# A change to a kernel

A Trainium2 kernel in Tile. Each change is traced through the code before it is run; then its result is given, and at the end why.

## The inputs

From the reference program:

~~~python
kernel_name = 'mk_conv_attn_hybrid_d2_conv_nhwc128_90e233'
def setup_inputs(seed: int = 0):
    np.random.seed(seed)
    _w = jnp.asarray
    def _rec_inputs():
        import jax
        import jax.numpy as jnp
        _gk = jax.random.key(seed)
        x = -0.0005207 + 1.001 * jax.random.normal(jax.random.fold_in(_gk, 1), (4, 32, 128, 128), jnp.float32)
        return x
    x = _rec_inputs()
    def _L0_conv_setup():
        import jax, jax.numpy as jnp
        import numpy as np
        R = 2
        key = jax.random.key(seed)
        k1, k2 = jax.random.split(key)
        x = jax.random.normal(k1, (4, 32, 128, 128), dtype=jnp.float32)
        gamma = jax.random.normal(k2, (1,), dtype=jnp.float32)
        return {'x': x, 'gamma': gamma}
    _L0_conv_all = _L0_conv_setup()
    _L0_conv_in = {k: v for k, v in _L0_conv_all.items() if k in ('gamma', )}
    del _L0_conv_all
    def _L1_attn_setup():
        import jax, jax.numpy as jnp
        import numpy as np
        B, N, D = (8, 8192, 128)
        H, KQ = (8, 64)
        key = jax.random.key(seed)
        k1, k2, k3, k4 = jax.random.split(key, 4)
        std = 0.02
        x = jax.random.normal(k1, (B, N, D), dtype=jnp.float32)
        Wk = jax.random.normal(k2, (H, KQ, D), dtype=jnp.float32) * std
        Wq = jax.random.normal(k3, (H, KQ, D), dtype=jnp.float32) * std
        Wv = jax.random.normal(k4, (H, D, D), dtype=jnp.float32) * std
        return {'x': x, 'Wk': Wk, 'Wq': Wq, 'Wv': Wv}
    _L1_attn_all = _L1_attn_setup()
    _L1_attn_in = {k: v for k, v in _L1_attn_all.items() if k in ('Wk', 'Wq', 'Wv', )}
    del _L1_attn_all
    def _L1_ffn_setup():
        import jax, jax.numpy as jnp
        import numpy as np
        B, N, D, C, E, K = (8, 8192, 128, 128, 8, 2)
        key = jax.random.key(seed)
        k0, k1, k2 = jax.random.split(key, 3)
        x = jax.random.normal(k0, (B, N, D), dtype=jnp.float32)
        router_w = jax.random.normal(k1, (D, E), dtype=jnp.float32) * 0.05
        router_b = jnp.zeros((E,), dtype=jnp.float32)
        expert_w = jax.random.normal(k2, (E, D, C), dtype=jnp.float32) * (1.0 / np.sqrt(D))
        expert_b = jnp.zeros((E, C), dtype=jnp.float32)
        return {'x': x, 'router_w': router_w, 'router_b': router_b, 'expert_w': expert_w, 'expert_b': expert_b}
    _L1_ffn_all = _L1_ffn_setup()
    _L1_ffn_in = {k: v for k, v in _L1_ffn_all.items() if k in ('router_w', 'router_b', 'expert_w', 'expert_b', )}
    del _L1_ffn_all
    return {
        "x": x,
        "L0_conv_gamma": _L0_conv_in["gamma"],
        "L1_attn_Wk": _L1_attn_in["Wk"],
        "L1_attn_Wq": _L1_attn_in["Wq"],
        "L1_attn_Wv": _L1_attn_in["Wv"],
        "L1_ffn_router_w": _L1_ffn_in["router_w"],
        "L1_ffn_router_b": _L1_ffn_in["router_b"],
        "L1_ffn_expert_w": _L1_ffn_in["expert_w"],
        "L1_ffn_expert_b": _L1_ffn_in["expert_b"],
    }
~~~

## The kernel

This version passes the check below.

~~~python
from contextlib import ExitStack
from functools import partial
import concourse.bass as bass
import concourse.tile as tile
from concourse import mybir
from concourse.bass import ts
from concourse.masks import make_identity
from concourse._compat import with_exitstack
F32 = mybir.dt.float32
BF16 = mybir.dt.bfloat16
AF = mybir.ActivationFunctionType
ALU = mybir.AluOpType
AX = mybir.AxisListType
PSUM = bass.MemoryType.PSUM
@with_exitstack
def kernel_body(
    ctx: ExitStack,
    tc: tile.TileContext,
    x: bass.AP,
    gamma: bass.AP,
    wk: bass.AP,
    wq: bass.AP,
    wv: bass.AP,
    router_w: bass.AP,
    router_b: bass.AP,
    expert_w: bass.AP,
    expert_b: bass.AP,
    out: bass.AP,
):
    nc = tc.nc
    P = 128
    B, C, H, W = x.shape
    N = (H // 2) * (W // 2)
    NB = N // P
    CH = 512
    NCH = N // CH
    NJ = CH // P
    HW2 = W // 2
    KT = 32
    S = 32
    NH, KQ, D = wk.shape
    E = router_w.shape[1]
    const = ctx.enter_context(tc.tile_pool(name="const", bufs=1))
    xin = ctx.enter_context(tc.tile_pool(name="xin", bufs=2))
    qpool = ctx.enter_context(tc.tile_pool(name="qpool", bufs=5))
    npool = ctx.enter_context(tc.tile_pool(name="npool", bufs=11))
    big1 = ctx.enter_context(tc.tile_pool(name="big1", bufs=1))
    opool = ctx.enter_context(tc.tile_pool(name="opool", bufs=NCH + 2))
    ppool = ctx.enter_context(tc.tile_pool(name="ppool", bufs=6))
    fpool = ctx.enter_context(tc.tile_pool(name="fpool", bufs=2))
    gpool = ctx.enter_context(tc.tile_pool(name="gpool", bufs=3))
    work = ctx.enter_context(tc.tile_pool(name="work", bufs=2))
    stat = ctx.enter_context(tc.tile_pool(name="stat", bufs=2))
    ps_e = ctx.enter_context(tc.tile_pool(name="ps_e", bufs=2, space=PSUM))
    ps_o = ctx.enter_context(tc.tile_pool(name="ps_o", bufs=1, space=PSUM))
    ps_g = ctx.enter_context(tc.tile_pool(name="ps_g", bufs=1, space=PSUM))
    ps_t = ctx.enter_context(tc.tile_pool(name="ps_t", bufs=2, space=PSUM))
    ps_y = ctx.enter_context(tc.tile_pool(name="ps_y", bufs=2, space=PSUM))
    def psum_t(name):
        return ps_t.tile([P, CH], F32, tag="pt", name=name)
    ident = const.tile([P, P], F32, tag="ident", name="ident")
    make_identity(nc, ident)
    neg_half = const.tile([P, 1], F32, tag="neg_half", name="neg_half")
    nc.gpsimd.memset(neg_half, -0.5)
    rank = const.tile([P, 1, E], F32, tag="rank", name="rank")
    for e in range(E):
        nc.gpsimd.memset(rank[:, :, e : e + 1], float(E - e))
    gam = const.tile([P, 1], F32, tag="gam", name="gam")
    rw_sb = const.tile([P, E], F32, tag="rw", name="rw_sb")
    rb_sb = const.tile([P, 1, E], F32, tag="rb", name="rb_sb")
    ew_sb = const.tile([P, E, D], F32, tag="ew", name="ew_sb")
    ebd = const.tile([P, 4, D], F32, tag="eb", name="ebd")
    nc.vector.memset(ebd, 0.0)
    at_sb = const.tile([P, NH, D], F32, tag="at", name="at_sb")
    wvx = const.tile([P, NH, D + E], F32, tag="wvx", name="wvx")
    matx = const.tile([P, D + 2 * E], F32, tag="matx", name="matx")
    srw = const.tile([P, 1, E], F32, tag="srw", name="srw")
    def pow_neg_half(dst, src):
        nc.gpsimd.tensor_tensor(dst, src, neg_half.to_broadcast(list(src.shape)), ALU.pow)
    def load_weights():
        nc.scalar.dma_start(gam, gamma.partition_broadcast(P))
        nc.scalar.dma_start(rb_sb[:, 0, :], router_b.partition_broadcast(P))
        nc.scalar.dma_start(rw_sb, router_w)
        for j in range(4):
            nc.scalar.dma_start(ebd[E * j : E * j + E, j, :], expert_b)
        nc.scalar.dma_start(ew_sb, expert_w.rearrange("e d c -> d e c"))
    def setup_weights():
        raw = big1.tile([P, 3, NH, D], F32, tag="xn", name="raw_w")
        wk_sb, wq_sb, wv_sb = raw[:KQ, 0], raw[:KQ, 1], raw[:, 2]
        nc.scalar.dma_start(wk_sb, wk.rearrange("h k d -> k h d"))
        nc.scalar.dma_start(wq_sb, wq.rearrange("h k d -> k h d"))
        nc.scalar.dma_start(wv_sb, wv.rearrange("h e d -> e h d"))
        yield
        for g in range(NH // 4):
            pa = psum_t(f"pa_{g}")
            pv = psum_t(f"pv_{g}")
            for j in range(4):
                h = 4 * g + j
                nc.tensor.matmul(pa[:, ts(j, D)], wk_sb[:, h, :], wq_sb[:, h, :], start=True, stop=True)
                nc.tensor.transpose(pv[:, ts(j, D)], wv_sb[:, h, :], ident)
            nc.vector.tensor_copy(at_sb[:, 4 * g : 4 * g + 4, :], pa.rearrange("p (h d) -> p h d", d=D))
            nc.vector.tensor_copy(wvx[:, 4 * g : 4 * g + 4, :D], pv.rearrange("p (h d) -> p h d", d=D))
            yield
        pw = psum_t("pw")
        for h in range(NH):
            nc.tensor.matmul(pw[:, ts(h, E)], wv_sb[:, h, :], rw_sb, start=True, stop=True)
        ones = work.tile([P, P], F32, tag="gT", name="ones")
        nc.vector.memset(ones, 1.0)
        nc.tensor.matmul(pw[:, ts(NH, E)], ones, rw_sb, start=True, stop=True)
        nc.vector.tensor_copy(wvx[:, :, D:], pw[:, : NH * E].rearrange("p (h e) -> p h e", e=E))
        nc.vector.tensor_copy(srw[:, 0, :], pw[:, ts(NH, E)])
        nc.vector.tensor_copy(matx[:, D + E :], rw_sb)
        yield
    def tokens(ap, b):
        return ap[b].rearrange("c (s k r) w -> s r c k w", s=2, r=2)
    def load_tokens(dst, b, k0, nk):
        src = tokens(x, b)
        for s in range(2):
            for r1 in range(2):
                p0 = s * 64 + r1 * 32
                nc.sync.dma_start(dst[p0 : p0 + 32], src[s, r1, :, k0 : k0 + nk, :])
    def prep(b, kc, st):
        xx = xin.tile([P, 8, HW2, 2], F32, tag="xx", name=f"xx_{b}_{kc}")
        load_tokens(xx.rearrange("p k w r -> p k (w r)"), b, 8 * kc, 8)
        qT = qpool.tile([P, 2, NJ, P], F32, tag="qT", name=f"qT_{b}_{kc}")
        st.setdefault("qT", {})[2 * kc] = qT[:, 0]
        st["qT"][2 * kc + 1] = qT[:, 1]
        yield
        for g in range(2):
            pt = psum_t(f"ptq_{b}_{kc}_{g}")
            for jj in range(2):
                for r2 in range(2):
                    k = 4 * g + 2 * jj
                    nc.tensor.transpose(
                        pt[:, ts(2 * jj + r2, P)], xx[:, k : k + 2, :, r2].rearrange("p k w -> p (k w)"), ident
                    )
            nc.vector.tensor_copy(
                qT[:, :, 2 * g : 2 * g + 2, :].rearrange("p s j (r c) -> p (j r) s c", c=64),
                pt.rearrange("p (m s c) -> p m s c", s=2, c=64),
            )
            yield
        ss = stat.tile([P, 2 * NJ], F32, tag="ss", name=f"ss_{b}_{kc}")
        for s in range(2):
            sq = work.tile([P, NJ, P], F32, tag="sq", name=f"sq_{b}_{kc}_{s}", bufs=1)
            nc.vector.tensor_tensor(sq, qT[:, s], qT[:, s], ALU.mult)
            nc.vector.tensor_reduce(ss[:, ts(s, NJ)], sq, AX.X, ALU.add)
            yield
        rn = stat.tile([P, 2 * NJ, 1], F32, tag="rn", name=f"rn_{b}_{kc}")
        pow_neg_half(rn[:, :, 0], ss)
        yield
        for s in range(2):
            qs = work.tile([P, NJ, P], F32, tag="qs", name=f"qs_{b}_{kc}_{s}", bufs=2)
            nc.vector.tensor_tensor(qs, qT[:, s], rn[:, ts(s, NJ)].to_broadcast([P, NJ, P]), ALU.mult)
            pt = psum_t(f"ptn_{b}_{kc}_{s}")
            for j in range(NJ):
                nc.tensor.transpose(pt[:, ts(j, P)], qs[:, j, :], ident)
            qn = npool.tile([P, CH], F32, tag="qn", name=f"qn_{b}_{2 * kc + s}")
            nc.scalar.activation(qn, pt, AF.Copy)
            st.setdefault("qn", {})[2 * kc + s] = qn
            yield
    late = []
    clock = [0]
    LAG = 4
    def transposed_share(b, st, i, jc, G):
        pg = ps_g.tile([P, CH], F32, tag="pg", name=f"pg_{b}_{i}_{jc}")
        for ib in range(NJ):
            nc.tensor.matmul(
                pg.rearrange("p (a f) -> p a f", a=4), st["qT"][i][:, ib, :], G[:, :, ib],
                start=(ib == 0), stop=(ib == NJ - 1),
            )
            junk = work.tile([P, 4, P], BF16, tag="junk", name=f"junk_{b}_{i}_{jc}_{ib}")
            nc.scalar.activation(
                junk, G[:, :, ib], AF.Copy, accum_out=st["sums"][:, NJ * i + ib, jc : jc + 1]
            )
            if ib == NJ - 1:
                o = st["o"][jc].rearrange("p (j a c) -> p a j c", a=4, c=S)
                nc.vector.tensor_tensor(o, o, pg.rearrange("p (a j c) -> p a j c", a=4, c=S), ALU.add)
            yield "done" if ib == NJ - 1 else None
    def attend(b, st):
        qT, qn = st.setdefault("qT", {}), st.setdefault("qn", {})
        st["sums"] = sums = stat.tile([P, NB, NCH + 1], F32, tag="sums", name=f"sums_{b}")
        nc.gpsimd.memset(sums[:, :, NCH:], 0.0)
        st["o"] = []
        for i in range(NCH):
            po = ps_o.tile([P, CH], F32, tag="po", name=f"po_{b}_{i}")
            ending = b == B - 1 and i == NCH - 1
            order = list(range(i)) + [i] if ending else [i] + list(range(i))
            pend, given = [], []
            count = [0]
            total = NJ * (i + 1) + NJ - 1
            def values(w, blk, lo, hi, i=i, po=po, count=count, total=total):
                count[0] += 1
                nc.tensor.matmul(
                    po[:, lo:hi], qT[blk // NJ][:, blk % NJ, :], w, start=(count[0] == 1), stop=(count[0] == total)
                )
            def flush(pend=pend):
                while pend:
                    pend.pop(0)()
            for jc in order:
                if jc < i:
                    F = fpool.tile([P, 4, NJ, NJ, S], F32, tag="F", name=f"F_{b}_{i}_{jc}")
                    Fb = F.rearrange("p q ib j c -> p ib q j c")
                else:
                    pts = [psum_t(f"ptd_{b}_{i}_0"), psum_t(f"ptd_{b}_{i}_1")]
                    below = {1: pts[0][:, 3 * P :], 2: pts[1][:, : 2 * P], 3: pts[0][:, : 3 * P]}
                for j in range(NJ):
                    t = NJ * jc + j
                    c0 = 0 if jc < i else P * j
                    pe = ps_e.tile([P, CH], F32, tag="pe", name=f"pe_{b}_{i}_{t}")
                    nc.tensor.matmul(pe[:, c0:], qn[jc][:, ts(j, P)], qn[i][:, c0:], start=True, stop=True)
                    pr = ppool.tile([P, CH], F32, tag="pr", name=f"pr_{b}_{i}_{t}")
                    nc.scalar.activation(pr[:, c0:], pe[:, c0:], AF.Exp, accum_out=sums[:, t, i : i + 1])
                    flush()
                    if j == 1:
                        pend.extend(given)
                        given.clear()
                    pend.append(partial(values, pr[:, c0:], t, c0, CH))
                    if jc < i:
                        nc.vector.transpose(Fb[:, :, :, j, :], pr)
                    for ib in range(j + 1, NJ) if jc == i else ():
                        pend.append(partial(nc.tensor.transpose, below[ib][:, ts(j, P)], pr[:, ts(ib, P)], ident))
                    clock[0] += 1
                    if late and late[0][0] <= clock[0]:
                        if next(late[0][1], "done") == "done":
                            late.pop(0)
                    yield
                if jc < i:
                    G = gpool.tile([P, 4, NJ, P], F32, tag="G", name=f"G_{b}_{i}_{jc}")
                    for a in range(4):
                        for q in range(4):
                            nc.sync.dma_start(
                                G[ts(q, S), a].rearrange("p ib f -> p (ib f)"),
                                F[ts(a, S), q].rearrange("p ib j c -> p (ib j c)"),
                            )
                    late.append((clock[0] + LAG, transposed_share(b, st, i, jc, G)))
                else:
                    gd = [ppool.tile([P, CH], F32, tag="pr", name=f"gd_{b}_{i}_{n}") for n in range(2)]
                    held = {1: gd[1][:, 3 * P :], 2: gd[0][:, : 2 * P], 3: gd[1][:, : 3 * P]}
                    for ib in (2, 3, 1):
                        w = held[ib]
                        nc.scalar.activation(
                            w, below[ib], AF.Copy, accum_out=sums[:, NJ * i + ib, NCH:]
                        )
                        given.append(partial(values, w, NJ * i + ib, 0, P * ib))
            pend.extend(given)
            flush()
            o = opool.tile([P, CH], F32, tag="o", name=f"o_{b}_{i}")
            nc.vector.tensor_copy(o, po)
            st["o"].append(o)
    def finish_late():
        while late:
            for _ in late.pop(0)[1]:
                pass
    def layer1(b, st, alone):
        T = big1.tile([P, KT, D], F32, tag="T", name=f"T_{b}")
        xn = big1.tile([P, KT, D], F32, tag="xn", name=f"xn_{b}")
        turn = [0]
        def psum_s(name):
            turn[0] += 1
            if alone and turn[0] % 4 == 1:
                return ps_o.tile([P, CH], F32, tag="po", name=name)
            if alone and turn[0] % 4 == 3:
                return ps_g.tile([P, CH], F32, tag="pg", name=name)
            return psum_t(name)
        def psum_y(name):
            turn[0] += 1
            if alone and turn[0] % 2:
                return ps_e.tile([P, CH], F32, tag="pe", name=name)
            return ps_y.tile([P, CH], F32, tag="py", name=name)
        load_tokens(T, b, 0, KT)
        yield
        den = stat.tile([P, NB], F32, tag="den", name=f"den_{b}")
        nc.vector.tensor_reduce(den, st["sums"], AX.X, ALU.add)
        rd = stat.tile([P, NB], F32, tag="rd", name=f"rd_{b}")
        nc.vector.reciprocal(rd, den)
        nc.vector.tensor_scalar(rd, rd, gam, None, ALU.mult)
        yield
        rsa, nba, sda = (stat.tile([P, KT, 1], F32, tag=nm, name=f"{nm}_{b}", bufs=1) for nm in ("rsa", "nba", "sda"))
        rsf, nbf = (stat.tile([P, KT, 1], F32, tag=nm, name=f"{nm}_{b}", bufs=1) for nm in ("rsf", "nbf"))
        def row_stats(nm, u, rs_all, nb_all):
            rs, nb = rs_all[:, ts(u, 8)], nb_all[:, ts(u, 8)]
            bs = stat.tile([P, 8, 6], F32, tag="bs", name=f"bs_{nm}_{u}")
            for j in range(8):
                nc.vector.bn_stats(bs[:, j, :], T[:, 8 * u + j, :])
                if j == 3:
                    yield
            sv = stat.tile([P, 8, 2], F32, tag="sv", name=f"sv_{nm}_{u}")
            nc.vector.tensor_tensor(sv, bs[:, :, 1:3], bs[:, :, 4:6], ALU.add)
            dm = stat.tile([P, 8, 1], F32, tag="dm", name=f"dm_{nm}_{u}")
            nc.vector.tensor_tensor(dm, bs[:, :, 1:2], bs[:, :, 4:5], ALU.subtract)
            nc.vector.scalar_tensor_tensor(dm, dm, 32.0, dm, ALU.mult, ALU.mult)
            nc.vector.tensor_tensor(dm, dm, sv[:, :, 1:2], ALU.add)
            nc.vector.tensor_scalar(dm, dm, 1.0 / D, 1e-5, ALU.mult, ALU.add)
            pow_neg_half(rs[:, :, 0], dm[:, :, 0])
            nc.vector.scalar_tensor_tensor(nb, sv[:, :, 0:1], -0.5, rs, ALU.mult, ALU.mult)
        def normalise(dst, k, rs, nb):
            nc.scalar.activation(dst, T[:, k, :], AF.Identity, scale=rs[:, k, :], bias=nb[:, k, :])
        keep = {}
        pgram = ps_y.tile([P, CH], F32, tag="py", name=f"pgram_{b}")
        def divide(kc):
            df = work.tile([P, 8, HW2, 2], F32, tag="wide", name=f"df_{b}_{kc}")
            for s in range(2):
                ch = 2 * kc + s
                pb = psum_s(f"pbd_{b}_{ch}")
                for j in range(NJ):
                    blk = NJ * ch + j
                    nc.tensor.transpose(pb[:, ts(j, P)], rd[:, blk : blk + 1].to_broadcast([P, P]), ident)
                o = st["o"][ch]
                for r2 in range(2):
                    rows = slice(r2 * 64, r2 * 64 + 64)
                    nc.vector.tensor_tensor(
                        df[s * 64 : s * 64 + 64, :, :, r2],
                        o[rows].rearrange("p (k w) -> p k w", w=HW2),
                        pb[rows].rearrange("p (k w) -> p k w", w=HW2),
                        ALU.mult,
                    )
                if s == 1:
                    tk = T[:, ts(kc, 8), :]
                    nc.gpsimd.tensor_tensor(tk, tk, df.rearrange("p k w r -> p k (w r)"), ALU.add)
                yield
        def transpose_rows(g):
            pt = psum_s(f"ptx_{b}_{g}")
            for j in range(4):
                nc.tensor.transpose(pt[:, ts(j, P)], xn[:, 4 * g + j, :], ident)
            if alone:
                if g % 4 == 0:
                    keep["G"] = gpool.tile([P, 4, 4, P], F32, tag="G", name=f"xnT_{b}_{g}")
                xnT = keep["G"][:, g % 4].rearrange("p j t -> p (j t)")
            else:
                xnT = work.tile([P, CH], F32, tag="grp", name=f"xnT_{b}_{g}", bufs=3)
            nc.scalar.activation(xnT, pt, AF.Copy)
            keep[g] = xnT
        def gram_rows(u):
            for k in range(8 * u, 8 * u + 8):
                nc.tensor.matmul(pgram[:, :D], xn[:, k, :], xn[:, k, :], start=(k == 0), stop=(k == KT - 1))
        for kc in range(6):
            if kc < 4:
                yield from divide(kc)
            if 1 <= kc < 5:
                yield from row_stats(f"a{b}", kc - 1, rsa, nba)
                yield
                for k in range(8 * kc - 8, 8 * kc):
                    normalise(xn[:, k, :], k, rsa, nba)
                yield
            if 2 <= kc:
                gram_rows(kc - 2)
                yield
                if alone:
                    transpose_rows(2 * kc - 4)
                    transpose_rows(2 * kc - 3)
        gram = work.tile([P, D], F32, tag="gram", name=f"gram_{b}", bufs=1)
        nc.vector.tensor_copy(gram, pgram[:, :D])
        yield
        gv = work.tile([P, NH, D + E], F32, tag="wide", name=f"gv_{b}")
        for h0 in range(0, NH, 3):
            nh = min(3, NH - h0)
            py = ps_y.tile([P, CH], F32, tag="py", name=f"pgv_{b}_{h0}")
            res = py[:, : nh * (D + E)]
            nc.tensor.matmul(res, gram, wvx[:, h0 : h0 + nh].rearrange("p h e -> p (h e)"), start=True, stop=True)
            dst = gv[:, h0 : h0 + nh].rearrange("p h e -> p (h e)")
            if h0 == 3:
                nc.scalar.activation(dst, res, AF.Copy)
            else:
                nc.vector.tensor_copy(dst, res)
            yield
        nc.vector.reciprocal(sda, rsa)
        pm = psum_s(f"pm_{b}")
        for h in range(NH):
            nc.tensor.matmul(pm[:, : D + E], at_sb[:, h, :], gv[:, h, :], start=(h == 0), stop=(h == NH - 1))
        nc.vector.tensor_copy(matx[:, : D + E], pm[:, : D + E])
        yield
        lg = stat.tile([P, KT, E], F32, tag="lg", name=f"lg_{b}", bufs=1)
        gate = stat.tile([P, KT + 12, E], F32, tag="gate", name=f"gate_{b}", bufs=1)
        nc.gpsimd.memset(gate[:, KT:, :], 0.0)
        normed = {}
        def attention_rows(u):
            la = stat.tile([P, 8, 2 * E], F32, tag="la", name=f"la_{b}_{u}")
            for j0 in range(0, 8, 3):
                nj = min(3, 8 - j0)
                pa = psum_s(f"pat_{b}_{u}_{j0}")
                for j in range(j0, j0 + nj):
                    k = 8 * u + j
                    nc.tensor.matmul(
                        pa[:, ts(j - j0, D + 2 * E)], keep[k // 4][:, ts(k % 4, P)], matx, start=True, stop=True
                    )
                pr = pa[:, : nj * (D + 2 * E)].rearrange("p (j d) -> p j d", d=D + 2 * E)
                tg = T[:, 8 * u + j0 : 8 * u + j0 + nj, :]
                nc.vector.tensor_tensor(tg, tg, pr[:, :, :D], ALU.add)
                nc.vector.tensor_copy(la[:, j0 : j0 + nj, :], pr[:, :, D:])
                yield
            return la
        def norm_rows(g):
            xg = work.tile([P, 4, D], F32, tag="grp", name=f"xg_{b}_{g}", bufs=3)
            for j in range(4):
                normalise(xg[:, j, :], 4 * g + j, rsf, nbf)
            normed[g] = xg
        def expert_rows(g):
            pt = psum_s(f"ptf_{b}_{g}")
            for j in range(4):
                nc.tensor.transpose(pt[:, ts(j, P)], normed[g][:, j, :], ident)
            nc.scalar.activation(xn[:, ts(g, 4), :], pt.rearrange("p (j t) -> p j t", t=P), AF.Copy)
        def router_rows(u, la):
            sh = [P, 8, E]
            rows = ts(u, 8)
            w1, w2 = (stat.tile(sh, F32, tag=nm, name=f"{nm}_{b}_{u}", bufs=1) for nm in ("lw1", "lw2"))
            nc.vector.tensor_tensor(w1, nba[:, rows].to_broadcast(sh), srw.to_broadcast(sh), ALU.mult)
            nc.vector.tensor_tensor(w1, la[:, :, E:], w1, ALU.subtract)
            nc.vector.tensor_tensor(w1, w1, sda[:, rows].to_broadcast(sh), ALU.mult)
            nc.vector.tensor_tensor(w1, w1, la[:, :, :E], ALU.add)
            nc.vector.tensor_tensor(w2, nbf[:, rows].to_broadcast(sh), srw.to_broadcast(sh), ALU.mult)
            nc.vector.tensor_tensor(w2, w2, rb_sb.to_broadcast(sh), ALU.add)
            nc.vector.tensor_tensor(w1, w1, rsf[:, rows].to_broadcast(sh), ALU.mult)
            nc.vector.tensor_tensor(lg[:, rows], w1, w2, ALU.add)
        def route(h):
            sh = [P, KT // 2, E]
            rows = slice(h * KT // 2, (h + 1) * KT // 2)
            mx, ms, dn = (stat.tile([P, KT // 2, 1], F32, tag=nm, name=f"{nm}_{b}_{h}") for nm in ("mx", "ms", "dn"))
            pr, o1, o2 = (stat.tile(sh, F32, tag=nm, name=f"{nm}_{b}_{h}", bufs=1) for nm in ("prob", "oh1", "oh2"))
            v = lg[:, rows]
            nc.vector.tensor_reduce(mx, v, AX.X, ALU.max)
            nc.vector.tensor_tensor(pr, v, mx.to_broadcast(sh), ALU.subtract)
            nc.scalar.activation(pr, pr, AF.Exp)
            yield
            nc.vector.scalar_tensor_tensor(o1, pr, 1.0, rank.to_broadcast(sh), ALU.is_equal, ALU.mult)
            nc.vector.tensor_reduce(ms, o1, AX.X, ALU.max)
            nc.vector.tensor_tensor(o1, o1, ms.to_broadcast(sh), ALU.is_equal)
            nc.vector.scalar_tensor_tensor(pr, o1, -2.0, pr, ALU.mult, ALU.add)
            yield
            nc.vector.tensor_reduce(mx, pr, AX.X, ALU.max)
            nc.vector.tensor_tensor(o2, pr, mx.to_broadcast(sh), ALU.is_equal)
            nc.vector.tensor_tensor(o2, o2, rank.to_broadcast(sh), ALU.mult)
            nc.vector.tensor_reduce(ms, o2, AX.X, ALU.max)
            yield
            nc.vector.tensor_tensor(o2, o2, ms.to_broadcast(sh), ALU.is_equal)
            nc.vector.tensor_scalar(dn, mx, 1.0, None, ALU.add)
            nc.vector.reciprocal(dn, dn)
            nc.vector.tensor_tensor(o2, o2, mx.to_broadcast(sh), ALU.mult)
            nc.vector.tensor_tensor(o1, o1, o2, ALU.add)
            nc.vector.tensor_tensor(gate[:, rows], o1, dn.to_broadcast(sh), ALU.mult)
            yield
        for u in range(6):
            for g in (2 * u, 2 * u + 1):
                if u < 4 and not alone:
                    transpose_rows(g)
                    yield
            if 0 <= u - 1 < 4:
                la = yield from attention_rows(u - 1)
                yield from row_stats(f"f{b}", u - 1, rsf, nbf)
                yield
                router_rows(u - 1, la)
                yield
            for g in (2 * u - 4, 2 * u - 3):
                if 0 <= u - 2 < 4:
                    norm_rows(g)
                    expert_rows(g)
                    yield
            if u in (2, 4):
                yield from route(u // 2 - 1)
        dst = tokens(out, b)
        for g in range(KT // 4):
            pt = psum_s(f"ptg_{b}_{g}")
            nc.tensor.transpose(pt[:, :P], gate[:, 4 * g : 4 * g + 16, :].rearrange("p j e -> p (j e)"), ident)
            gT = work.tile([P, P], F32, tag="gT", name=f"gT_{b}_{g}", bufs=2)
            nc.vector.tensor_copy(gT, pt[:, :P])
            pb = psum_s(f"pbe_{b}_{g}")
            nc.tensor.matmul(pb, gT, ebd.rearrange("p j c -> p (j c)"), start=True, stop=True)
            acc = work.tile([P, 4, D], F32, tag="acc", name=f"acc_{b}_{g}", bufs=2)
            nc.vector.tensor_tensor(acc, T[:, ts(g, 4), :], pb.rearrange("p (j c) -> p j c", c=D), ALU.add)
            yield
            for jj in range(2):
                tmp = work.tile([P, 2, 4, D], F32, tag="wide", name=f"tmp_{b}_{g}_{jj}")
                for jk in range(2):
                    j = 2 * jj + jk
                    k = 4 * g + j
                    py = psum_y(f"py_{b}_{k}_0")
                    nc.tensor.matmul(py, xn[:, k, :], ew_sb[:, 0:4, :], start=True, stop=True)
                    for e in range(4):
                        nc.vector.scalar_tensor_tensor(
                            acc[:, j, :], py[:, ts(e, D)], gate[:, k, e : e + 1], acc[:, j, :], ALU.mult, ALU.add
                        )
                    yield
                    py = psum_y(f"py_{b}_{k}_1")
                    nc.tensor.matmul(py, xn[:, k, :], ew_sb[:, 4:8, :], start=True, stop=True)
                    for e in range(4):
                        nc.scalar.activation(
                            tmp[:, jk, e, :], py[:, ts(e, D)], AF.Copy, scale=gate[:, k, 4 + e : 5 + e]
                        )
                    yield
                nc.gpsimd.tensor_tensor(tmp[:, :, 0:2], tmp[:, :, 0:2], tmp[:, :, 2:4], ALU.add)
                nc.gpsimd.tensor_tensor(tmp[:, :, 0], tmp[:, :, 0], tmp[:, :, 1], ALU.add)
                rows = acc[:, 2 * jj : 2 * jj + 2, :]
                nc.gpsimd.tensor_tensor(rows, rows, tmp[:, :, 0], ALU.add)
            for s in range(2):
                for r1 in range(2):
                    p0 = s * 64 + r1 * 32
                    nc.sync.dma_start(dst[s, r1, :, ts(g, 4), :], acc[p0 : p0 + 32])
    states = [{} for _ in range(B)]
    STEPS = NJ * NCH * (NCH + 1) // 2
    LAST = STEPS - NJ * NCH
    SIDE = 152
    first = prep(0, 0, states[0])
    next(first)
    load_weights()
    for _ in first:
        pass
    for b in range(B):
        streams = []
        if b == 0:
            for kc, begin, end in ((1, 0, 8), (2, 10, 26), (3, 30, 60)):
                streams.append((prep(0, kc, states[0]), begin, end, 9))
            streams.append((setup_weights(), 60, 70, 3))
        else:
            p = states[b - 1]
            work_left = layer1(b - 1, p, False)
            streams.append((work_left, 9, 138, SIDE))
        if b + 1 < B:
            for kc, at in enumerate((96, 121, 128, 134)):
                streams.append((prep(b + 1, kc, states[b + 1]), at, at + 9, 9))
        done = [0] * len(streams)
        for t, _ in enumerate(attend(b, states[b])):
            for n, (steps, begin, end, count) in enumerate(streams):
                while t >= begin and done[n] * (end - begin) < (t + 1 - begin) * count:
                    next(steps, None)
                    done[n] += 1
        for steps, *_ in streams:
            for _ in steps:
                pass
    finish_late()
    last = states[B - 1]
    for _ in layer1(B - 1, last, True):
        pass
_INS = [
    "x",
    "L0_conv_gamma",
    "L1_attn_Wk",
    "L1_attn_Wq",
    "L1_attn_Wv",
    "L1_ffn_router_w",
    "L1_ffn_router_b",
    "L1_ffn_expert_w",
    "L1_ffn_expert_b",
]
_OUTS = [((4, 32, 128, 128), "float32")]
def kernel(**inputs):
    import numpy as _np
    import concourse.bacc as _bacc
    import concourse.tile as _tile
    from concourse import mybir as _mybir
    from concourse.bass_utils import run_bass_kernel_spmd as _run
    nc = _bacc.Bacc("TRN2", target_bir_lowering=False, num_devices=1)
    arrays, args = {}, []
    for name in _INS:
        a = _np.ascontiguousarray(inputs[name])
        arrays[f"in_{name}_dram"] = a
        args.append(nc.dram_tensor(f"in_{name}_dram", a.shape, _mybir.dt.from_np(a.dtype), kind="ExternalInput").ap())
    for i, (shape, dtype) in enumerate(_OUTS):
        dt = _mybir.dt.from_np(_np.dtype(dtype))
        args.append(nc.dram_tensor(f"out_{i}_dram", shape, dt, kind="ExternalOutput").ap())
    with _tile.TileContext(nc) as tc:
        kernel_body(tc, *args)
    r = _run(nc, [arrays], core_ids=[0])
    got = tuple(r.results[0][f"out_{i}_dram"] for i in range(len(_OUTS)))
    return got[0]
~~~

## The check

Each version is built for the chip and then run in the instruction-level simulator with its race detector on. The run must end, and the outputs must be finite and agree with the reference within bounds. A version can fail by a data race, a semaphore race, a deadlock, NaN or inf, wrong values, a read of memory that it has not written, or a refusal by the build. The simulator fills memory that was never written with NaN and refuses most reads of bytes that still belong to an earlier tile. Tile gives a tile its slot at its first write; tiles of one tag take their slots in the order in which the code first writes them, while other ready work may be reordered; a deadlock over slots is found when the kernel is built. The race detector takes semaphore waits and drains, with what follows from them, as order. Queue order serves between TensorE's matmuls and transposes, except in the row-tile case below; on another engine it does not order a compute instruction's write after an earlier compute instruction's read, whatever the distance. It also counts as data races, when nothing orders them, two engines on one PSUM bank and 32-partition quadrant, reads included; two matmuls from different row tiles of one tiling mode into one bank and quadrant; and two Pool instructions in which different Q7 cores both read or both write the same 16 partitions, the cores being counted from each operand's start partition. A wait on an engine's compute instruction covers its earlier compute instructions. Most reads of SBUF or PSUM bytes last written under another tensor's name are refused, padding included.

## Change 1, to the kernel above

~~~diff
--- before.py
+++ after.py
@@ -160,7 +160,7 @@
             yield
     late = []
     clock = [0]
-    LAG = 4
+    LAG = 56
     def transposed_share(b, st, i, jc, G):
         pg = ps_g.tile([P, CH], F32, tag="pg", name=f"pg_{b}_{i}_{jc}")
         for ib in range(NJ):
@@ -175,6 +175,7 @@
             if ib == NJ - 1:
                 o = st["o"][jc].rearrange("p (j a c) -> p a j c", a=4, c=S)
                 nc.vector.tensor_tensor(o, o, pg.rearrange("p (a j c) -> p a j c", a=4, c=S), ALU.add)
+                st["due"] -= 1
             yield "done" if ib == NJ - 1 else None
     def attend(b, st):
         qT, qn = st.setdefault("qT", {}), st.setdefault("qn", {})
@@ -219,8 +220,9 @@
                         nc.vector.transpose(Fb[:, :, :, j, :], pr)
                     for ib in range(j + 1, NJ) if jc == i else ():
                         pend.append(partial(nc.tensor.transpose, below[ib][:, ts(j, P)], pr[:, ts(ib, P)], ident))
-                    clock[0] += 1
+                    clock[0] += 2 * (CH - c0) // P
                     if late and late[0][0] <= clock[0]:
+                        clock[0] += NJ
                         if next(late[0][1], "done") == "done":
                             late.pop(0)
                     yield
@@ -233,6 +235,7 @@
                                 F[ts(a, S), q].rearrange("p ib j c -> p (ib j c)"),
                             )
                     late.append((clock[0] + LAG, transposed_share(b, st, i, jc, G)))
+                    st["due"] = st.get("due", 0) + 1
                 else:
                     gd = [ppool.tile([P, CH], F32, tag="pr", name=f"gd_{b}_{i}_{n}") for n in range(2)]
                     held = {1: gd[1][:, 3 * P :], 2: gd[0][:, : 2 * P], 3: gd[1][:, : 3 * P]}
@@ -269,6 +272,7 @@
             return ps_y.tile([P, CH], F32, tag="py", name=name)
         load_tokens(T, b, 0, KT)
         yield
+        assert st["due"] == 0
         den = stat.tile([P, NB], F32, tag="den", name=f"den_{b}")
         nc.vector.tensor_reduce(den, st["sums"], AX.X, ALU.add)
         rd = stat.tile([P, NB], F32, tag="rd", name=f"rd_{b}")
@@ -497,7 +501,8 @@
     states = [{} for _ in range(B)]
     STEPS = NJ * NCH * (NCH + 1) // 2
     LAST = STEPS - NJ * NCH
-    SIDE = 152
+    SIDE = 166
+    BEGIN = 14
     first = prep(0, 0, states[0])
     next(first)
     load_weights()
@@ -512,9 +517,9 @@
         else:
             p = states[b - 1]
             work_left = layer1(b - 1, p, False)
-            streams.append((work_left, 9, 138, SIDE))
+            streams.append((work_left, BEGIN, 140, SIDE))
         if b + 1 < B:
-            for kc, at in enumerate((96, 121, 128, 134)):
+            for kc, at in enumerate((96, 124, 131, 137)):
                 streams.append((prep(b + 1, kc, states[b + 1]), at, at + 9, 9))
         done = [0] * len(streams)
         for t, _ in enumerate(attend(b, states[b])):
~~~

### Trace

**Step 1. The hunks.**
- `LAG = 56`: the distance added to `clock[0]` when a share enters `late`. It decides how long a `G` tile (tag "G", 3 slots) and `qT[i]` stay live.
- `st["due"] -= 1`: a Python counter, at the last `ib` of a share.
- `clock[0] += 2 * (CH - c0) // P`, and `+= NJ` for each share step: the clock's units.
- `st["due"] = st.get("due", 0) + 1`: at the append.
- `assert st["due"] == 0`: in `layer1`, at the second `next`, before `den` reads `sums`.
- `SIDE = 166`, `BEGIN = 14`, end 140: emission rate of `layer1` (pt, py, o, T, xn slots).
- prep starts 96, 124, 131, 137: xx, qT, qn, pt slots.

No instruction, operand or tile shape changes; only emission order does.

**Step 2. Constants.** x is (4, 32, 128, 128), so N = 4096, NCH = 8, NJ = 4, STEPS = 144. Row `i` starts at step 0, 4, 12, 24, 40, 60, 84, 112. An off-diagonal step adds 8; a diagonal group adds 8, 6, 4, 2, in all 20. Each share needs four `next` calls, at most one a step, each adding 4.

**Step 3. Can a fourth `G` be written while three shares are pending?** First trips, batch 0:
- Steps 0–3 end at 20, steps 4–7 at 40, steps 8–11 at 72. Share A1 is due at 128.
- Steps 12–15 end at 92, steps 16–19 at 124; A2 is due at 180.
- Step 20: 132, so A1 starts. It ends in step 23 at 172, and A3 is due at 228.
- Row 3: A2 runs in steps 24–27 (208). A3 runs in 30–33 (272). A4 is due at 304, A5 at 344. A4 starts in step 37; after step 39 the clock is 332 and A6 is due at 388. Live: A4, A5, A6, which is three.
- Row 4: A4 ends in step 40, A5 in 44, A6 in 48. A7, A8, A9 and A10 are due at 472, 508, 548 and 596; A7 ends in step 57 before A10 is appended after step 59. Live: three.

Middle, row 5: after steps 75, 79 and 83 the clock is 708, 756, 804. A11 ends in step 76, A12 in 80, A13 in 84. Each append finds two unfinished shares.

Row 6: after step 111 the clock is 1108 and A19, A20, A21 are live.

Row 7: A19 ends in 113, A20 in 117, A21 in 121, A22 in 128, A23 in 132, A24 in 136, A25 in 140. After step 143 the clock is 1468, with A26 (three calls made, one left), A27 (due 1476) and A28 (due 1524).

So never more than three are pending in code order. A new `G` takes a slot whose readers are already emitted; no cycle arises there.

**Step 4. Does the assert hold at its moment?** `done[n] * (end - begin) < (t + 1 - begin) * count` with begin 14, end 140, count 166: at t = 14, 0 < 166 and 126 < 166 hold, 252 < 166 does not. Both the `load_tokens` call and the assert call fall at t = 14, after attend's step 14.

Batch 1: t0 gives 1476, A26 ends (1480). t1 gives 1486, A27 starts; it ends at t4 (1516). t5 gives 1522, below 1524, so nothing. t6 gives 1526 and A28 starts; t7 1536, t8 1548, t9 1560 and A28 ends. `due` of batch 0 is 0 at t = 9, five steps early.

After step 11 the clock is 1576 with nothing pending, which is batch 0's 72 plus 1504. The dynamics repeat, so the transitions into batches 2 and 3 are the same. `late` entries of the new batch carry their own `st`.

**Step 5. The last batch.** `ending` puts 0..6 before 7. From step 112: 1120; A19 ends in 113 (1132); A20 gets two calls by 115 (1156); A22 is due at 1212. Live: A20, A21, A22. A20 ends in 117, A21 in 121, and this repeats. `finish_late()` exhausts the rest, each passing the decrement, before `layer1(B - 1, last, True)` reaches its assert. Its "G" tiles `keep["G"]` are written after all shares have been emitted.

**Step 6. Are all reads of a late share still valid?** `st["o"][jc]` has jc < i, so it was appended at the end of row jc. Late shares of row 7 read `qT[7]`, in the kc = 3 tile. qpool has 5 slots: the next batch's kc 0 takes the spare, kc 1, 2, 3 take the old kc 0, 1, 2. The old kc 3 is needed only by the batch after, at step 96. Row 5 shares, reading old kc 2, end by step 92. `sums` has two slots, and `den` is emitted after every share's `accum_out`; Tile orders that read.

**Step 7. Does prep now collide with qT or qn?** Old kc 0 is last used by `values` for chunk 1, steps 120–123, flushed in step 124; prep kc 1 starts at 124. Old kc 1's last `values` is flushed in step 132; prep kc 2 starts at 131 and first writes qT at t = 132, after that flush. Old kc 2's last `values` is flushed in step 140, prep kc 3 starts at 137: its qT copy waits for later `values`, which need `po`, `pr` and qT but no "pt" slot in row 7's off-diagonal steps. No cycle. Starting kc 3 at 137 leaves two of its nine calls after t = 143; `for steps, *_ in streams` drains them before the next attend, so `qn[7]` exists. npool: 11 slots, old chunks 0–4 are freed by step 135, and shares do not read qn.

**Step 8. layer1 timing and the o slots.** layer1 has 151 yields, so 152 calls finish it; 152·126/166 is about 115, so it ends near t = 129, and further calls are `next(steps, None)`. opool has 10 slots: eight old `o` plus `o_b_0` and `o_b_1`. `o_b_2` is emitted at t = 24 and needs old `o` 0, read in the third call, t = 15. Old `o` 1 follows at t = 16, and `o_b_3` comes at t = 40.

Call three needs a "pt" slot during diagonal row 2 (steps 12–15), whose `pts` were first written in step 13. Their release needs only Exp, transposes and the Copy into `gd`, none of which waits on layer1. T and xn, one slot each, belong to a layer1 that finished in the previous batch, and to `raw_w` from steps 60–70 of batch 0.

**Step 9. Engine rules.** No operand changes. pg keeps its four-matmul group, `start` at ib 0 and `stop` at ib 3. Other matmuls fall between its calls in other banks; as the Trainium skill's PSUM page states, a `first_mm` clears bits only in its own bank and quadrants, so the partial sum survives.

**Step 10. Forecast.** The riskiest place is the delayed share against `den`; the clock trace closes it at t = 9, before `assert st["due"] == 0` at t = 14. Three live `G` tiles fit three slots exactly. No fault was found, and a pass is expected.

Verdict before the run: it passes the check (chance of passing: 93 in 100).

### Result

The version deadlocked.

~~~text
DeadlockException: Deadlock detected!
Tile gate_1_6310 (needed by I-6311, InstMemset from kernel.py::378) is waiting for a slot of tag 'gate' of pool 'stat' (bufs=1); all of that tag's slots are held by gate_0_3087.
Tile sums_3_8836 (needed by I-8837, InstMemset from kernel.py::183) is waiting for a slot of tag 'sums' of pool 'stat' (bufs=2); all of that tag's slots are held by sums_1_2390, sums_2_5613.
Tile lw1_0_1_3380 (needed by I-3382, InstTensorTensor from kernel.py::410) is waiting for a slot of tag 'lw1' of pool 'stat' (bufs=1); all of that tag's slots are held by lw1_0_0_3249.
Tile xnT_0_3_3133 (needed by I-3134, InstActivation from kernel.py::335) is waiting for a slot of tag 'grp' of pool 'work' (bufs=3); all of that tag's slots are held by xnT_0_0_3094, xnT_0_1_3110, xnT_0_2_3126.
Tile ptd_1_4_1_3157 (needed by I-3179, InstMatmult from kernel.py::199) is waiting for a slot of tag 'pt' of pool 'ps_t' (bufs=2); all of that tag's slots are held by ptd_1_4_0_3156, ptx_0_3_3128.
Tile pe_1_4_2_3283 (needed by I-3284, InstMatmult from kernel.py::211) is waiting for a slot of tag 'pe' of pool 'ps_e' (bufs=2); all of that tag's slots are held by pe_1_4_0_3239, pe_1_4_1_3259.
Tile xx_2_2_5335 (needed by I-5336, InstDMACopy from kernel.py::121) is waiting for a slot of tag 'xx' of pool 'xin' (bufs=2); all of that tag's slots are held by xx_2_0_4473, xx_2_1_5171.
Tile T_1_5789 (needed by I-5791, InstDMACopy from kernel.py::121) is waiting for a slot of tag 'T' of pool 'big1' (bufs=1); all of that tag's slots are held by T_0_2566.
If the tiles on a line above must be live at the same time, raise bufs= for their tag or give some of them another tag.
  line 564, in kernel: with _tile.TileContext(nc) as tc:
~~~

## Trying a fix

In the message `ptd_1_4_1` lacks a "pt" slot: `ptd_1_4_0` and `ptx_0_3` hold both. `xnT_0_3`, the copy that frees `ptx_0_3`, needs a "grp" slot, held by `xnT_0_0` to `xnT_0_2`. Rows 0 to 3 in `xnT_0_0` are read through `pat_0_0_3`. Counted by yields, `ptx_0_3` falls in call 35 and `pat_0_0_3` in call 37. `BEGIN = 14` with rate 166/126 gives 36 calls after step 40; step 41 then writes both `ptd` tiles first, so `pat_0_0_3` queues behind `ptd_1_4_1` and the cycle closes. The former schedule had made 38 calls. A repair by an earlier start must make call 37 by step 40 and keep calls 43 to 45 and 57 to 59 (`ptx` 5 and 7) uncut. The start does this without more PSUM or "grp" slots.

~~~diff
--- before.py
+++ after.py
@@ -503,5 +503,5 @@
     LAST = STEPS - NJ * NCH
     SIDE = 166
-    BEGIN = 14
+    BEGIN = 12
     first = prep(0, 0, states[0])
     next(first)
~~~

At rate 166/128, 38 calls precede the `ptd` writes of step 41, so `pat_0_0_3` comes first. After steps 12, 24, 60, 84 and 112 the counts are 2, 17, 64, 95 and 131, none inside a dangerous window. The assert moves to step 12, still after step 9, where `due` reaches 0. Tile sizes and slot counts stay. A later deadlock that this one hid is the remaining risk, though the traced `G`, `o` and `qT` lifetimes fit. Chance of passing: 88 in 100.

The patched version passed the check.

The run confirms that this one-line patch removes the deadlock and that none followed; the patched version was not run on a chip. It cures the fault by restoring a safe first-write order, with no dependency added. Of the change it gives up two steps of the later start; the end at 140 and `SIDE = 166` stay. Safety still rests on timing: the `pts` pair, which takes both "pt" slots at once, is the other place to mend. Making call 37 by step 40 is one repair, not the only one: holding call 35 back until both `ptd` tiles of row 4 are written would also keep this cycle from closing.

## Why change 1 failed

The deciding rule, stated with the check, is that one tag's tiles take slots in first-write order. `ptd_1_4_0` cannot free by itself either: `for ib in (2, 3, 1)` first writes `gd[0]` from `pts[1]`, and `gd[1]`, which drains `pts[0]`, comes later in tag "pr".

The passing code protected itself only by timing: start 9, end 138 and count 152 put the first two `attention_rows(0)` tiles at t = 38 and 39. `BEGIN = 12` puts them at those same steps again.

On a chip. The build stops while the instructions are being ordered, so no program exists and nothing reaches a chip.

The trace in hindsight. Step 8 went wrong. It tested only call three against row 2 and concluded "Their release needs only Exp, transposes and the Copy into `gd`, none of which waits on layer1." That assumed both `ptd` tiles already had slots. Their transposes need the second "pt" slot, which a `layer1` tile may hold, and that tile may itself wait for a later `layer1` tile.

Step 8 counted the 151 yields correctly but placed only the first calls of `layer1` and its end. Placing `transpose_rows(3)` and the first two tiles of `attention_rows(0)` against the start of row 4, with `bufs=3` on tag "grp", would have shown that the `ptd` pair cut between them. Step 1 listed pt and xn slots for the `SIDE` hunk, yet "grp" was never visited. Step 10 ranked the delayed share as the main risk; its arithmetic on `due` holds, and the patched version keeps that share's delay, but it was not the deciding place.

To carry over. When a change shifts when one generator's steps are emitted beside another's, write out the first-write order of each shared tag around every place that holds two or more slots at once, and follow what frees each holder through its other tags.
